# A change to a kernel

A Trainium2 kernel in Tile for eight cores. Each change is traced through the code before it is run; then its result is given, and at the end why.

## The inputs

From the reference program:

~~~python
kernel_name = 'mk_sandwich_d1_jaxref_r4_da796e'
~~~

The reference program's inputs, by name, type and shape, before any split over the cores:

~~~text
L0_attn_x: bfloat16 [8, 512, 512]
L0_attn_w_attn: bfloat16 [512, 1536]
L0_attn_b_attn: bfloat16 [1536]
L0_attn_w_proj: bfloat16 [512, 512]
L0_attn_b_proj: bfloat16 [512]
L0_ffn_w_fc: bfloat16 [2048, 512]
L0_ffn_w_proj: bfloat16 [512, 2048]
~~~

## The kernel

This version passes the check below.

~~~python
from contextlib import ExitStack
from concourse import mybir, bass
from concourse.libnrt import PhysicalAddress, get_dma_mask_from_physical, logical_to_physical_core_id
BF = mybir.dt.bfloat16
F32 = mybir.dt.float32
I32 = mybir.dt.int32
ACT = mybir.ActivationFunctionType
ALU = mybir.AluOpType
AX = mybir.AxisListType
ET = mybir.EngineType
T, E, H, HD, F = 512, 512, 16, 32, 2048
NT = T // 128
NE = E // 128
BUSY = (ET.PE, ET.Activation, ET.DVE, ET.Pool)
GROUPS = [list(range(8))]
ROOT_E = 22.625
V_SCALE = ROOT_E / E ** 0.5
def input_shard_spec():
    a = ("core_a", "core_b", "hbm")
    return {
        "L0_attn_x": (a, None, None),
        "L0_ffn_w_fc": (a, None),
        "L0_ffn_w_proj": (None, a),
    }
def kernel(tc, ins, outs):
    nc = tc.nc
    out = outs[0]
    V, S, G, PE = nc.vector, nc.scalar, nc.gpsimd, nc.tensor
    with ExitStack() as es:
        sb = es.enter_context(tc.sbuf_pool(name="sb", bufs=1))
        wk = es.enter_context(tc.sbuf_pool(name="wk", bufs=3))
        ps = es.enter_context(tc.psum_pool(name="ps", bufs=1))
        xin = ins["L0_attn_x"][0].rearrange("(i p) e -> p i e", p=128)
        wa = ins["L0_attn_w_attn"].rearrange("(c p) (w e) -> p c w e", p=128, w=3)
        x = [sb.tile([128, E], BF, name=f"x{i}") for i in range(NT)]
        wqk = [sb.tile([128, NE, 2, 256], BF, name=f"wqk{k}") for k in range(2)]
        wfc = sb.tile([128, 2, E], BF, name="wfc")
        wpj = sb.tile([128, NE, 256], BF, name="wpj")
        wv = sb.tile([128, NE, E], BF, name="wv")
        wo = sb.tile([128, NE, E], BF, name="wo")
        nc.sync.dma_start(out=x[0][:], in_=xin[:, 0, :])
        nc.scalar.dma_start(out=x[1][:], in_=xin[:, 1, :])
        nc.sync.dma_start(out=wqk[0][:, :, 0, :], in_=wa[:, :, 0, 0:256])
        nc.scalar.dma_start(out=wqk[0][:, :, 1, :], in_=wa[:, :, 1, 0:256])
        nc.sync.dma_start(out=wfc[:], in_=ins["L0_ffn_w_fc"].rearrange("(q p) d -> p q d", p=128))
        nc.sync.dma_start(out=wpj[:], in_=ins["L0_ffn_w_proj"].rearrange("(c p) h -> p c h", p=128))
        nc.sync.dma_start(out=wv[:], in_=wa[:, :, 2, :])
        nc.sync.dma_start(out=x[2][:], in_=xin[:, 2, :])
        nc.sync.dma_start(out=x[3][:], in_=xin[:, 3, :])
        nc.sync.dma_start(out=wqk[1][:, :, 0, :], in_=wa[:, :, 0, 256:512])
        nc.sync.dma_start(out=wqk[1][:, :, 1, :], in_=wa[:, :, 1, 256:512])
        nc.sync.dma_start(out=wo[:], in_=ins["L0_attn_w_proj"].rearrange("(c p) e -> p c e", p=128))
        ba = ins["L0_attn_b_attn"]
        bv = sb.tile([128, E], BF, name="bv")
        bqk_r = sb.tile([8, 128], BF, name="bqk_r")
        bo = sb.tile([1, E], BF, name="bo")
        es.enter_context(tc.manual_schedule(engines={ET.PE, ET.Activation, ET.DVE, ET.Pool}))
        wsrc = sb.tile([128, 512], BF, name="wsrc")
        V.memset(wsrc[:], 0.0)
        ident = sb.tile([128, 128], BF, name="ident")
        G.memset(ident[:], 0.0)
        G.affine_select(ident[:], ident[:], [[-1, 128]], ALU.not_equal, 1.0, base=0, channel_multiplier=1)
        nhalf = sb.tile([128, 8], F32, name="nhalf")
        G.memset(nhalf[:], -0.5)
        G.dma_start(out=bqk_r[:], in_=ba[0:1024].rearrange("(g p) -> g p", p=128))
        ones_f = sb.tile([128, 128], F32, name="ones_f")
        ones_b = sb.tile([128, 128], BF, name="ones_b")
        vaug = sb.tile([128, NT, H, HD + 1], BF, name="vaug")
        hT = [sb.tile([128, 16, 128], BF, name=f"hT{j}") for j in range(NT)]
        warm = ps.tile([128, 512], F32, name="warm", tag="mm", bufs=2)
        for _ in range(10):
            PE.matmul(warm[:], lhsT=wsrc[:, 0:128], rhs=wsrc[:], start=True, stop=True)
        def rsqrt(dst, src):
            G.tensor_tensor(dst, src, nhalf[:, 0:src.shape[-1]], ALU.pow)
        def transpose4(src4):
            t = ps.tile([128, 4, 128], BF, name="tp", tag="av", bufs=2)
            for c in range(4):
                PE.transpose(t[:, c, :], src4(c), ident[:])
            return t
        xnT = sb.tile([128, NE, T], BF, name="xnT")
        mv = sb.tile([128, NT, 2], F32, name="mv1")
        ve = sb.tile([128, NT], F32, name="ve1")
        r1 = [sb.tile([128, 1], F32, name=f"r1_{k}") for k in range(NT)]
        sums = sb.tile([128, 2], F32, name="sums")
        junk = sb.tile([128, 1024], BF, name="junk")
        xn = {}
        def ln_stats(i):
            st = wk.tile([128, 6], F32, name="st")
            V.bn_stats(st[:], x[i][:])
            V.bn_aggr(mv[:, i, :], st[:])
            V.tensor_scalar(ve[:, i:i + 1], mv[:, i, 1:2], 1e-5, None, ALU.add)
            rsqrt(r1[i][:], ve[:, i:i + 1])
        def ln_stats_act(i):
            S.activation(junk[:, 0:E], x[i][:], ACT.Copy, accum_out=sums[:, 0:1])
            S.activation(junk[:, 0:E], x[i][:], ACT.Square, accum_out=sums[:, 1:2])
        def ln_stats_act2(i):
            V.tensor_scalar(mv[:, i, 0:1], sums[:, 0:1], 1.0 / E, None, ALU.mult)
            m2 = wk.tile([128, 1], F32, name="m2")
            V.scalar_tensor_tensor(m2[:], mv[:, i, 0:1], 1.0, mv[:, i, 0:1], ALU.mult, ALU.mult)
            V.tensor_scalar(mv[:, i, 1:2], sums[:, 1:2], 1.0 / E, 1e-5, ALU.mult, ALU.add)
            V.tensor_tensor(ve[:, i:i + 1], mv[:, i, 1:2], m2[:], ALU.subtract)
            rsqrt(r1[i][:], ve[:, i:i + 1])
        def ln_apply(i):
            xn[i] = wk.tile([128, E], BF, name="xn", bufs=4)
            V.tensor_scalar(xn[i][:], x[i][:], mv[:, i, 0:1], r1[i][:], ALU.subtract, ALU.mult)
        def x_T(i, copy):
            t = transpose4(lambda c: xn[i][:, c * 128:(c + 1) * 128])
            copy(xnT[:, :, i * 128:(i + 1) * 128], t[:])
        def v_proj(i):
            p = ps.tile([128, E], F32, name="mm", tag="mm", bufs=2)
            for c in range(NE):
                PE.matmul(p[:], lhsT=xnT[:, c, i * 128:(i + 1) * 128], rhs=wv[:, c, :], start=c == 0, stop=c == NE - 1)
            V.scalar_tensor_tensor(vaug[:, i, :, 0:HD], p[:].rearrange("p (h d) -> p h d", d=HD), V_SCALE,
                                   bv[:].rearrange("p (h d) -> p h d", d=HD), ALU.mult, ALU.add)
        asum = sb.tile([128, 2], F32, name="asum")
        every_s = sb.tile([128, 8, 2], F32, name="every_s")
        bqk = sb.tile([128, 4, 2], F32, name="bqk")
        w1r = sb.tile([128, NE, 256], BF, name="w1r")
        w2r = sb.tile([128, 2, E], BF, name="w2r")
        ln_stats_act(1)
        ln_stats(0)
        ln_stats_act2(1)
        ln_apply(0)
        ln_apply(1)
        G.dma_start(out=bv[:], in_=ba[1024:1536].partition_broadcast(128))
        G.dma_start(out=bo[:], in_=ins["L0_attn_b_proj"][:].rearrange("(o e) -> o e", o=1))
        G.memset(vaug[:, :, :, HD:HD + 1], ROOT_E)
        G.memset(ones_f[:], 1.0)
        G.memset(ones_b[:], 1.0)
        x_T(0, S.copy)
        x_T(1, S.copy)
        tb = ps.tile([128, 8], BF, name="tb", tag="mm", bufs=2)
        PE.transpose(tb[:], bqk_r[:], ident[0:8, 0:8])
        V.tensor_copy(bqk[:], tb[:].rearrange("p (w g) -> p g w", w=2))
        S.activation(junk[:], wfc[:].rearrange("p c o -> p (c o)"), ACT.Abs, accum_out=asum[:, 0:1])
        S.activation(junk[:], wpj[:].rearrange("p c o -> p (c o)"), ACT.Abs, accum_out=asum[:, 1:2])
        with tc.collective(replica_groups=GROUPS, shared_outs=[every_s[:]], sems=1) as cc:
            cc.remote_dma_broadcast_einops(every_s[:], asum[:], remote_sem=cc.sems[0], repeat="R p f -> S p R f")
            cc.wait_inc(cc.sems[0], 16, acquire=[every_s[:]])
        qk = [sb.tile([128, 4, 2, 256], BF, name=f"qk{k}") for k in range(2)]
        O = [sb.tile([128, 2, E], BF, name=f"O{j}") for j in range(2)]
        ri_all = sb.tile([128, 16, 2, 2], F32, name="ri_all")
        def qk_proj(half, g):
            p = ps.tile([128, 2, 256], F32, name="mm", tag="mm", bufs=2)
            for which in range(2):
                w = wqk[g // 2][:, :, which, (g % 2) * 128:(g % 2 + 1) * 128]
                for c in range(NE):
                    PE.matmul(p[:, which, :], lhsT=w[:, c, :], rhs=xnT[:, c, half * 256:half * 256 + 256], start=c == 0, stop=c == NE - 1)
            V.tensor_tensor(qk[half][:, g], p[:], bqk[:, g, :].unsqueeze(2).to_broadcast([128, 2, 256]), ALU.add)
        class Unit:
            def __init__(self, g, pr, half):
                self.g, self.pr, self.half = g, pr, half
                self.q0 = half * 256
                tiles = [(i, max(self.q0, i * 128)) for i in range(2 * half + 2)]
                self.chunks = [tiles] if half == 0 else [tiles[0:2], tiles[2:4]]
                self.pt = {}
            def scores(self, n):
                g, pr, q0 = self.g, self.pr, self.q0
                ch = self.chunks[n]
                sc = ps.tile([128, 2, 512], F32, name="sc", tag="sc", bufs=2)
                p = wk.tile([128, 2, 512], BF, name="pt", bufs=6)
                off = 0
                for i, t0 in ch:
                    w = q0 + 256 - t0
                    for hh in range(2):
                        a = 32 * (2 * pr + hh)
                        PE.matmul(sc[:, hh, off:off + w], lhsT=qk[i // 2][a:a + 32, g, 1, (i % 2) * 128:(i % 2 + 1) * 128],
                                  rhs=qk[self.half][a:a + 32, g, 0, t0 - q0:256], start=True, stop=True, tile_position=(a, 0))
                    self.pt[i] = (p, off, t0)
                    off += w
                S.activation(p[:, :, 0:off], sc[:, :, 0:off], ACT.Exp)
                for i, t0 in ch:
                    if i * 128 >= q0:
                        o = self.pt[i][1]
                        G.affine_select(p[:, :, o:o + 128], p[:, :, o:o + 128], [[0, 2], [1, 128]], ALU.is_ge, 0.0, base=0, channel_multiplier=-1)
            def values(self):
                g, pr, half = self.g, self.pr, self.half
                bank = ps.tile([128, 512], F32, name="av", tag="av", bufs=2)
                av = bank[:, 0:4 * HD + 4].rearrange("p (j h d) -> p j h d", j=2, h=2)
                for _ in range(2):
                    PE.matmul(bank[:, 256:512], lhsT=wsrc[:, 0:128], rhs=wsrc[:, 0:256], start=True, stop=True)
                for jj in range(2):
                    j = 2 * half + jj
                    for hh in range(2):
                        for i in range(j + 1):
                            p, o, t0 = self.pt[i]
                            o += j * 128 - t0
                            PE.matmul(av[:, jj, hh, :], lhsT=p[:, hh, o:o + 128], rhs=vaug[:, i, 4 * g + 2 * pr + hh, :], start=i == 0, stop=i == j)
                ri = ri_all[:, half * 8 + 2 * g + pr]
                V.reciprocal(ri, av[:, :, :, HD])
                c0 = 128 * g + 64 * pr
                V.tensor_tensor(O[half][:, :, c0:c0 + 64].rearrange("p j (h d) -> p j h d", d=HD), av[:, :, :, 0:HD],
                                ri.unsqueeze(3).to_broadcast([128, 2, 2, HD]), ALU.mult)
        cnt = sb.tile([128, 1], F32, name="cnt")
        flag = sb.tile([1, 1], I32, name="flag")
        def count_safe():
            lo = wk.tile([128, 64], F32, name="lo", bufs=1)
            f = ri_all[:].rearrange("p u j h -> p (u j h)")
            V.tensor_scalar(lo[:], f, 2.0 ** -60, None, ALU.is_gt)
            V.scalar_tensor_tensor(lo[:], f, 2.0 ** 60, lo[:], ALU.is_lt, ALU.mult, accum_out=cnt[:])
        def set_flag():
            n = ps.tile([1, 1], F32, name="n", tag="av", bufs=2)
            PE.matmul(n[:], lhsT=cnt[:], rhs=ones_f[:, 0:1], start=True, stop=True)
            V.tensor_scalar(flag[:], n[:], 64.0 * 128 - 0.5, None, ALU.is_lt)
        def attention_true_max():
            for h in range(H):
                g, a = h // 4, 32 * (h % 4)
                for j in range(NT):
                    w = (j + 1) * 128
                    sc = ps.tile([128, 2, 512], F32, name="sc", tag="sc", bufs=2)
                    for i in range(j + 1):
                        PE.matmul(sc[:, 0, i * 128:(i + 1) * 128], lhsT=qk[j // 2][a:a + 32, g, 0, (j % 2) * 128:(j % 2 + 1) * 128],
                                  rhs=qk[i // 2][a:a + 32, g, 1, (i % 2) * 128:(i % 2 + 1) * 128], start=True, stop=True, tile_position=(a, 0))
                    s = wk.tile([128, E], F32, name="zz", bufs=2)
                    V.tensor_copy(s[:, 0:w], sc[:, 0, 0:w])
                    G.affine_select(s[:, w - 128:w], s[:, w - 128:w], [[-1, 128]], ALU.is_ge, -3e38, base=0, channel_multiplier=1)
                    nm = wk.tile([128, 1], F32, name="nmu")
                    V.tensor_reduce(nm[:], s[:, 0:w], axis=AX.X, op=ALU.max)
                    V.tensor_scalar(nm[:], nm[:], -1.0, None, ALU.mult)
                    p = wk.tile([128, 2, 512], BF, name="pt", bufs=6)
                    S.activation(p[:, 0, 0:w], s[:, 0:w], ACT.Exp, bias=nm[:])
                    t = ps.tile([128, 4, 128], BF, name="tp", tag="av", bufs=2)
                    for i in range(j + 1):
                        PE.transpose(t[:, i, :], p[:, 0, i * 128:(i + 1) * 128], ident[:])
                    V.tensor_copy(p[:, 1, 0:w], t[:].rearrange("p i t -> p (i t)")[:, 0:w])
                    av = ps.tile([128, HD + 1], F32, name="av1", tag="av", bufs=2)
                    for i in range(j + 1):
                        PE.matmul(av[:], lhsT=p[:, 1, i * 128:(i + 1) * 128], rhs=vaug[:, i, h, :], start=i == 0, stop=i == j)
                    ri = wk.tile([128, 1], F32, name="mu2")
                    V.reciprocal(ri[:], av[:, HD:HD + 1])
                    V.tensor_scalar(O[j // 2][:, j % 2, h * HD:(h + 1) * HD], av[:, 0:HD], ri[:], None, ALU.mult)
        gam = sb.tile([128, 2], F32, name="gam")
        thr = sb.tile([128, 2], F32, name="thr")
        nthr = sb.tile([128, 2], F32, name="nthr")
        w1m = sb.tile([128, 1024], BF, name="w1m")
        w2m = sb.tile([128, 1024], BF, name="w2m")
        csm = sb.tile([128, 4], F32, name="csm")
        w1T = sb.tile([128, 8, 1024], BF, name="w1T")
        w2T = sb.tile([128, 8, 1024], BF, name="w2T")
        cs8 = sb.tile([128, 8, 4], F32, name="cs8")
        csb = sb.tile([128, E], F32, name="csb")
        def w_transposes(n):
            if n < 2:
                t = transpose4(lambda c: wfc[:, n, c * 128:(c + 1) * 128])
                V.tensor_copy(w1r[:, :, n * 128:(n + 1) * 128], t[:])
            else:
                q = n - 2
                t = transpose4(lambda c: wpj[:, c, q * 128:(q + 1) * 128])
                V.tensor_copy(w2r[:, q, :].rearrange("p (c o) -> p c o", o=128), t[:])
        def gammas():
            tot = sb.tile([128, 2], F32, name="tot")
            V.tensor_reduce(tot[:], every_s[:].rearrange("p r f -> p f r"), axis=AX.X, op=ALU.add)
            pg = ps.tile([128, 2], F32, name="pg", tag="av", bufs=2)
            PE.matmul(pg[:], lhsT=ones_f[:], rhs=tot[:], start=True, stop=True)
            V.tensor_scalar(gam[:], pg[:], 1.0 / (F * E), None, ALU.mult)
            V.tensor_scalar(thr[:], gam[:], 1e-6, 0.5, ALU.add, ALU.mult)
            V.tensor_scalar(nthr[:], thr[:], -1.0, None, ALU.mult)
        def ternary(k, src, dst):
            f = src[:].rearrange("p c o -> p (c o)")
            lt = wk.tile([128, 1024], BF, name="lt", bufs=1)
            V.tensor_scalar(lt[:], f, nthr[:, k:k + 1], None, ALU.is_lt)
            V.scalar_tensor_tensor(dst[:], f, thr[:, k:k + 1], lt[:], ALU.is_gt, ALU.subtract)
        def my_colsum():
            pc = ps.tile([128, 4], F32, name="pc", tag="av", bufs=2)
            for c in range(4):
                for q in range(2):
                    PE.matmul(pc[:, c:c + 1], lhsT=w2m[:, q * 512 + c * 128:q * 512 + c * 128 + 128], rhs=ones_b[:, 0:1], start=q == 0, stop=q == 1)
            V.tensor_copy(csm[:], pc[:])
        def colsum():
            cs = sb.tile([128, 4], F32, name="cs")
            V.tensor_reduce(cs[:], cs8[:].rearrange("p r c -> p c r"), axis=AX.X, op=ALU.add)
            dg = sb.tile([128, 4, 128], F32, name="dg")
            pcs = ps.tile([128, E], F32, name="pcs", tag="mm", bufs=2)
            for c in range(4):
                V.tensor_scalar(dg[:, c, :], ident[:], cs[:, c:c + 1], None, ALU.mult)
                PE.matmul(pcs[:, c * 128:(c + 1) * 128], lhsT=ones_f[:], rhs=dg[:, c, :], start=True, stop=True)
            V.tensor_copy(csb[:], pcs[:])
        x1 = [sb.tile([128, E], F32, name=f"x1_{j}") for j in range(NT)]
        mr = [sb.tile([128, 1], F32, name=f"mr{j}") for j in range(NT)]
        x2 = [sb.tile([128, E], BF, name=f"x2_{j}") for j in range(NT)]
        x2T = [sb.tile([128, NE, 128], BF, name=f"x2T{j}") for j in range(NT)]
        def stats(src):
            st = wk.tile([128, 6], F32, name="st")
            V.bn_stats(st[:], src)
            m = wk.tile([128, 2], F32, name="m")
            V.bn_aggr(m[:], st[:])
            return m
        def bridge(j, tag="mm"):
            t = transpose4(lambda c: O[j // 2][:, j % 2, c * 128:(c + 1) * 128])
            oT = wk.tile([128, NE, 128], BF, name="oT")
            V.tensor_copy(oT[:], t[:])
            yield
            p = ps.tile([128, E], F32, name="mm", tag=tag, bufs=2)
            for c in range(NE):
                PE.matmul(p[:], lhsT=oT[:, c, :], rhs=wo[:, c, :], start=c == 0, stop=False)
            PE.matmul(p[:], lhsT=ones_b[0:1, :], rhs=bo[:], start=False, stop=True)
            m = stats(p[:])
            v = wk.tile([128, 1], F32, name="v")
            V.tensor_scalar(v[:], m[:, 1:2], 1e-5, None, ALU.add)
            r = wk.tile([128, 1], F32, name="r")
            rsqrt(r[:], v[:])
            yield
            V.scalar_tensor_tensor(x1[j][:], p[:], r[:], x[j][:], ALU.mult, ALU.add)
            V.tensor_tensor(mr[j][:], m[:, 0:1], r[:], ALU.mult)
            m = stats(x1[j][:])
            v = wk.tile([128, 1], F32, name="v")
            V.tensor_scalar(v[:], m[:, 1:2], 1.0 + 1e-6, 1e-11, ALU.mult, ALU.add)
            r = wk.tile([128, 1], F32, name="r")
            rsqrt(r[:], v[:])
            yield
            V.tensor_scalar(x2[j][:], x1[j][:], m[:, 0:1], r[:], ALU.subtract, ALU.mult)
            yield
            t = transpose4(lambda c: x2[j][:, c * 128:(c + 1) * 128])
            V.tensor_copy(x2T[j][:], t[:])
            yield
        w1v = w1T[:].rearrange("p r (c q o) -> p r c q o", c=NE, q=2)
        w2v = w2T[:].rearrange("p r (q o) -> p r q o", q=2)
        res = [sb.tile([128, E], BF, name=f"res{j}") for j in range(NT)]
        h2 = {}
        def ffn1(j, half):
            if half == 0 and j not in h2:
                h2[j] = wk.tile([128, 16, 128], BF, name="h2", bufs=2)
            sc = ps.tile([128, 2, 512], F32, name="sc", tag="sc", bufs=2)
            for kk in range(8):
                k = half * 8 + kk
                for c in range(NE):
                    PE.matmul(sc[:, kk // 4, (kk % 4) * 128:(kk % 4 + 1) * 128], lhsT=w1v[:, k // 2, c, k % 2, :], rhs=x2T[j][:, c, :],
                              start=c == 0, stop=c == NE - 1)
            S.activation(hT[j][:, half * 8:half * 8 + 8, :], sc[:].rearrange("p b (k t) -> p (b k) t", t=128), ACT.Gelu, scale=gam[:, 0:1])
        def squares(j):
            for half in range(2):
                h = hT[j][:, half * 8:half * 8 + 8, :]
                V.tensor_tensor(h2[j][:, half * 8:half * 8 + 8, :], h, h, ALU.mult)
        acc = {}
        def sums(j):
            gr = ps.tile([128, 2], F32, name="gr", tag="av", bufs=2)
            for n, src in ((0, hT[j]), (1, h2[j])):
                for k in range(16):
                    PE.matmul(gr[:, n:n + 1], lhsT=src[:, k, :], rhs=ones_b[:, 0:1], start=k == 0, stop=k == 15)
            acc[j, 0] = gr
        def product(j):
            if (j, 1) not in acc:
                acc[j, 1] = ps.tile([128, E], F32, name="mm", tag="mm", bufs=2)
            for k in range(16):
                PE.matmul(acc[j, 1][:], lhsT=hT[j][:, k, :], rhs=w2v[:, k // 2, k % 2, :], start=k == 0, stop=k == 15)
        def finish(j):
            gr, p = acc[j, 0], acc[j, 1]
            nmu = wk.tile([128, 1], F32, name="nmu")
            V.tensor_scalar(nmu[:], gr[:, 0:1], -1.0 / F, None, ALU.mult)
            mu2 = wk.tile([128, 1], F32, name="mu2")
            V.tensor_scalar(mu2[:], nmu[:], nmu[:], -1e-6, ALU.mult, ALU.add)
            v = wk.tile([128, 1], F32, name="v")
            V.scalar_tensor_tensor(v[:], gr[:, 1:2], 1.0 / F, mu2[:], ALU.mult, ALU.subtract)
            r = wk.tile([128, 1], F32, name="r")
            rsqrt(r[:], v[:])
            z = wk.tile([128, E], F32, name="z", bufs=2)
            V.scalar_tensor_tensor(z[:], csb[:], nmu[:], p[:], ALU.mult, ALU.add)
            m = stats(z[:])
            cj = wk.tile([128, 1], F32, name="cj")
            V.tensor_scalar(cj[:], r[:], gam[:, 1:2], None, ALU.mult)
            c2 = wk.tile([128, 1], F32, name="c2")
            V.tensor_tensor(c2[:], cj[:], cj[:], ALU.mult)
            v2 = wk.tile([128, 1], F32, name="v2")
            V.tensor_scalar(v2[:], m[:, 1:2], c2[:], 1e-5, ALU.mult, ALU.add)
            r2 = wk.tile([128, 1], F32, name="r2")
            rsqrt(r2[:], v2[:])
            g = wk.tile([128, 1], F32, name="g")
            V.tensor_tensor(g[:], r2[:], cj[:], ALU.mult)
            nk = wk.tile([128, 1], F32, name="nk")
            V.scalar_tensor_tensor(nk[:], m[:, 0:1], g[:], mr[j][:], ALU.mult, ALU.add)
            zz = wk.tile([128, E], F32, name="zz", bufs=2)
            V.tensor_scalar(zz[:], z[:], g[:], nk[:], ALU.mult, ALU.subtract)
            V.tensor_tensor(res[j][:], zz[:], x1[j][:], ALU.add)
        units = {(g, pr, h): Unit(g, pr, h) for g in range(4) for pr in range(2) for h in range(2)}
        A = lambda g, pr: units[g, pr, 0]
        B = lambda g, pr: units[g, pr, 1]
        br = [bridge(j) for j in range(NT)]
        step = lambda j: next(br[j])
        qk_proj(0, 0)
        qk_proj(0, 1)
        A(0, 0).scores(0)
        A(0, 1).scores(0)
        ln_stats(2)
        ln_stats(3)
        V.tensor_scalar(bv[:], bv[:], V_SCALE, None, ALU.mult)
        v_proj(0)
        A(1, 0).scores(0)
        v_proj(1)
        A(1, 1).scores(0)
        A(0, 0).values()
        qk_proj(0, 2)
        A(0, 1).values()
        w_transposes(0)
        w_transposes(1)
        qk_proj(0, 3)
        A(2, 0).scores(0)
        A(1, 0).values()
        A(2, 1).scores(0)
        w_transposes(2)
        w_transposes(3)
        ln_apply(2)
        ln_apply(3)
        A(1, 1).values()
        A(3, 0).scores(0)
        x_T(2, S.copy)
        gammas()
        x_T(3, S.copy)
        A(3, 1).scores(0)
        A(2, 0).values()
        ternary(0, w1r, w1m)
        qk_proj(1, 0)
        A(2, 1).values()
        v_proj(2)
        B(0, 0).scores(0)
        A(3, 0).values()
        with tc.collective(replica_groups=GROUPS, shared_outs=[w1T[:], w2T[:], cs8[:]], sems=3) as cc:
            cc.remote_dma_broadcast_einops(w1T[:], w1m[:], remote_sem=cc.sems[0], repeat="R p f -> S p R f")
            ternary(1, w2r, w2m)
            B(0, 0).scores(1)
            A(3, 1).values()
            v_proj(3)
            B(0, 1).scores(0)
            step(0)
            qk_proj(1, 1)
            B(0, 1).scores(1)
            my_colsum()
            cc.remote_dma_broadcast_einops(w2T[:], w2m[:], remote_sem=cc.sems[1], repeat="R p f -> S p R f")
            cc.remote_dma_broadcast_einops(cs8[:], csm[:], remote_sem=cc.sems[2], repeat="R p f -> S p R f")
            cc.wait_inc(cc.sems[0], 16, acquire=[w1T[:]])
            cc.wait_inc(cc.sems[1], 16, acquire=[w2T[:]])
            cc.wait_inc(cc.sems[2], 16, acquire=[cs8[:]])
        B(0, 0).values()
        step(0)
        B(1, 0).scores(0)
        step(1)
        B(1, 0).scores(1)
        B(0, 1).values()
        qk_proj(1, 2)
        B(1, 1).scores(0)
        step(0)
        B(1, 1).scores(1)
        step(1)
        B(1, 0).values()
        step(0)
        B(2, 0).scores(0)
        qk_proj(1, 3)
        B(2, 0).scores(1)
        B(1, 1).values()
        step(1)
        B(2, 1).scores(0)
        step(0)
        B(2, 1).scores(1)
        B(2, 0).values()
        step(1)
        B(3, 0).scores(0)
        B(3, 0).scores(1)
        B(2, 1).values()
        step(1)
        B(3, 1).scores(0)
        B(3, 1).scores(1)
        B(3, 0).values()
        ffn1(0, 0)
        B(3, 1).values()
        count_safe()
        step(2)
        step(3)
        ffn1(0, 1)
        step(2)
        step(3)
        ffn1(1, 0)
        set_flag()
        step(2)
        step(3)
        ffn1(1, 1)
        step(2)
        step(3)
        product(0)
        unsafe = nc.values_load(flag[0:1, 0:1], min_val=0, max_val=1, engines=BUSY)
        with tc.If(unsafe != 0, preferred_fallthrough_block=True):
            attention_true_max()
            for j in range(NT):
                for _ in bridge(j, "sc"):
                    pass
            for j in range(2):
                ffn1(j, 0)
                ffn1(j, 1)
            product(0)
        step(2)
        step(3)
        squares(0)
        sums(0)
        squares(1)
        colsum()
        every = [sb.tile([128, 8, E], BF, name=f"every{j}") for j in range(NT)]
        ov = out.rearrange("b (j p) e -> p b j e", p=128)
        with tc.collective(replica_groups=GROUPS, shared_outs=[e[:] for e in every], sems=NT) as cc:
            def send(j):
                for arm in tc.SwitchCoreId([ET.Pool, ET.SP]):
                    rank = arm.logical % 8
                    chip = arm.logical - rank
                    phys = [logical_to_physical_core_id(chip + k, arm.node_id_4, trn_type="TRN2") for k in range(8)]
                    masks = [get_dma_mask_from_physical(phys[k], phys[0]) for k in range(8)]
                    if rank:
                        pa = PhysicalAddress.from_phys(phys[0], node_id=arm.node_id_4)
                        cc.remote_dma(every[j][:, rank, :], res[j][:], remote_sem=cc.sems[j], pid=pa.pnc, routing_id=pa.rid, dma_engine_mask=masks[rank])
                    else:
                        if j == 0:
                            cc.wait_entry_barrier(synchronizes=[every[k][:] for k in range(NT)])
                        nc.sync.dma_start(out=ov[:, 0, j, :], in_=res[j][:])
                        cc.wait_inc(cc.sems[j], sum(bin(m).count("1") for m in masks[1:]), acquire=[every[j][:]])
                        nc.sync.dma_start(out=ov[:, 1:8, j, :], in_=every[j][:, 1:8, :])
            finish(0)
            send(0)
            ffn1(2, 0)
            ffn1(2, 1)
            product(1)
            sums(1)
            squares(2)
            finish(1)
            send(1)
            ffn1(3, 0)
            ffn1(3, 1)
            product(2)
            sums(2)
            squares(3)
            finish(2)
            send(2)
            sums(3)
            product(3)
            finish(3)
            send(3)
~~~

## The check

Each version is built for the chip and then run in the instruction-level simulator with its race detector on. The run must end, and the outputs must be finite and agree with the reference within bounds. A version can fail by a data race, a semaphore race, a deadlock, NaN or inf, wrong values, a read of memory that it has not written, or a refusal by the build. The simulator fills memory that was never written with NaN and refuses most reads of bytes that still belong to an earlier tile. Tile gives a tile its slot at its first write; tiles of one tag take their slots in the order in which the code first writes them, while other ready work may be reordered; a deadlock over slots is found when the kernel is built.

## Change 1, to the kernel above

~~~diff
--- before.py
+++ after.py
@@ -278,6 +278,7 @@
         x1 = [sb.tile([128, E], F32, name=f"x1_{j}") for j in range(NT)]
         mr = [sb.tile([128, 1], F32, name=f"mr{j}") for j in range(NT)]
         x2 = [sb.tile([128, E], BF, name=f"x2_{j}") for j in range(NT)]
+        oT = [sb.tile([128, NE, 128], BF, name=f"oT{j}") for j in range(NT)]
         x2T = [sb.tile([128, NE, 128], BF, name=f"x2T{j}") for j in range(NT)]
         def stats(src):
             st = wk.tile([128, 6], F32, name="st")
@@ -287,12 +288,11 @@
             return m
         def bridge(j, tag="mm"):
             t = transpose4(lambda c: O[j // 2][:, j % 2, c * 128:(c + 1) * 128])
-            oT = wk.tile([128, NE, 128], BF, name="oT")
-            V.tensor_copy(oT[:], t[:])
+            V.tensor_copy(oT[j][:], t[:])
             yield
             p = ps.tile([128, E], F32, name="mm", tag=tag, bufs=2)
             for c in range(NE):
-                PE.matmul(p[:], lhsT=oT[:, c, :], rhs=wo[:, c, :], start=c == 0, stop=False)
+                PE.matmul(p[:], lhsT=oT[j][:, c, :], rhs=wo[:, c, :], start=c == 0, stop=False)
             PE.matmul(p[:], lhsT=ones_b[0:1, :], rhs=bo[:], start=False, stop=True)
             m = stats(p[:])
             v = wk.tile([128, 1], F32, name="v")
@@ -374,7 +374,7 @@
         units = {(g, pr, h): Unit(g, pr, h) for g in range(4) for pr in range(2) for h in range(2)}
         A = lambda g, pr: units[g, pr, 0]
         B = lambda g, pr: units[g, pr, 1]
-        br = [bridge(j) for j in range(NT)]
+        br = [bridge(j, "mm" if j < 2 else "sc") for j in range(NT)]
         step = lambda j: next(br[j])
         qk_proj(0, 0)
         qk_proj(0, 1)
@@ -465,32 +465,36 @@
         step(2)
         step(3)
         ffn1(0, 1)
-        step(2)
-        step(3)
+        set_flag()
         ffn1(1, 0)
-        set_flag()
-        step(2)
-        step(3)
+        unsafe = nc.values_load(flag[0:1, 0:1], min_val=0, max_val=1, engines=BUSY)
+        squares(0)
         ffn1(1, 1)
-        step(2)
-        step(3)
         product(0)
-        unsafe = nc.values_load(flag[0:1, 0:1], min_val=0, max_val=1, engines=BUSY)
         with tc.If(unsafe != 0, preferred_fallthrough_block=True):
             attention_true_max()
             for j in range(NT):
                 for _ in bridge(j, "sc"):
-                    pass
+                    if j > 1:
+                        break
             for j in range(2):
                 ffn1(j, 0)
                 ffn1(j, 1)
+            squares(0)
             product(0)
         step(2)
         step(3)
-        squares(0)
+        squares(1)
+        product(1)
+        step(2)
+        step(3)
         sums(0)
-        squares(1)
         colsum()
+        step(2)
+        step(3)
+        sums(1)
+        step(2)
+        step(3)
         every = [sb.tile([128, 8, E], BF, name=f"every{j}") for j in range(NT)]
         ov = out.rearrange("b (j p) e -> p b j e", p=128)
         with tc.collective(replica_groups=GROUPS, shared_outs=[e[:] for e in every], sems=NT) as cc:
@@ -513,13 +517,11 @@
             send(0)
             ffn1(2, 0)
             ffn1(2, 1)
-            product(1)
-            sums(1)
-            squares(2)
             finish(1)
             send(1)
             ffn1(3, 0)
             ffn1(3, 1)
+            squares(2)
             product(2)
             sums(2)
             squares(3)
~~~

### Trace

1. The diff, hunk by hunk:
 - New `oT = [sb.tile([128, NE, 128], BF, ...)]`: four persistent SBUF tiles replace the rotating `wk` tile `oT`.
 - `bridge` writes and reads `oT[j]`.
 - `br` gives bridges 2 and 3 PSUM tag `sc` instead of `mm`.
 - Before the If: the second, third and fourth step pairs of bridges 2 and 3 go; `set_flag()` and `values_load` come earlier; `squares(0)` is added.
 - In the If: bridges 2 and 3 stop after their first yield; `squares(0)` is added.
 - After the If: `squares(1)`, `product(1)`, `sums(0)`, `colsum()` and `sums(1)` are interleaved with four step pairs. Tags `mm`, `av` and `sc` are involved.
 - In the collective: `product(1)` and `sums(1)` go, and `squares(2)` moves behind `ffn1(3, 1)`.

2. `oT`. Each tile takes 4 × 128 × 2 = 1024 bytes per partition. Four are 4 KiB against three buffers of 1 KiB before, so growth is 1 KiB. The writer is `V.tensor_copy(oT[j][:], t[:])` in the first generator segment, and the reader is the matmul `lhsT=oT[j][:, c, :]` in the second. For j = 0 and j = 3 alike the write precedes the read under the same name. Closed.

3. Does each bridge still run five segments? Bridge 2 steps once after `count_safe()`, then four times after the If: matmul and statistics, x1, x2, x2T. Five in total, with four yields between and one at the end, so `next` never raises StopIteration. `x2T[2]` is written before `ffn1(2, 0)` reads it.

4. Could the unsafe branch leave bridges 2 and 3 stale? `attention_true_max()` rewrites all of O. `for _ in bridge(j, "sc")` with `if j > 1: break` runs only the transpose and the copy into `oT[j]`. The outer generator's second segment then reads the new `oT[2]`, since the buffer is shared. Bridges 0 and 1 run to the end and rewrite x1, mr, x2 and x2T. `ffn1(0..1)`, `squares(0)` and `product(0)` are repeated; `squares(1)` comes after the If, so it sees the final `hT[1]`. The data flow closes.

5. Flag. `set_flag()` follows `count_safe()`, which writes `cnt`; `values_load` reads `flag` after it. `ri_all` is complete because `B(3, 1).values()` stands before `count_safe()`. The `n` tile on `av` is read at once by the `is_lt` line. Closed.

6. `squares(0)` earlier: `h2[0]` is made in `ffn1(0, 0)`, and `hT[0]` is complete after `ffn1(0, 1)`. `h2` has `bufs=2`; the third tile is first written by `squares(2)`, after `sums(0)` read the first. Closed.

7. Tag `sc`, `bufs=2`. The second segments of bridges 2 and 3 take one slot each. Their last reader is `V.scalar_tensor_tensor(x1[j][:], p[:], ...)` in the third segment, which runs at the next step pair with no `sc` tile first written between. The next `sc` user is `ffn1(2, 0)`. Closed.

8. Tag `mm`, `bufs=2`, from `product(0)` on. First writes in code order:
 - `product(0)`: `acc[0, 1]`, slot one. The If's second `product(0)` finds `(0, 1)` in `acc` and reuses it.
 - `product(1)`: `acc[1, 1]`, slot two, now before the collective.
 - `colsum()`: `pcs = ps.tile([128, E], F32, name="pcs", tag="mm", bufs=2)`, the third.
 Which slot can `pcs` take? The only read of `acc[0, 1]` is in `finish(0)`: `V.scalar_tensor_tensor(z[:], csb[:], nmu[:], p[:], ALU.mult, ALU.add)`. The only read of `acc[1, 1]` is the same line in `finish(1)`. Both stand after `colsum()`.

9. Can `finish(0)` run before `pcs` gets its slot? Its `z` line also reads `csb`, whose only writer is `V.tensor_copy(csb[:], pcs[:])` at the end of `colsum()`. So the matmul into `pcs` needs a release by the `z` line; the `z` line needs `csb`; `csb` needs `pcs`. This is a true data cycle, independent of how the engines are ordered. `finish(1)` needs `csb` in the same way, so neither slot can be freed.

10. Check against the earlier order: `product(0)` took one slot, `colsum()` the other, and `pcs` was released by the `csb` copy. `product(1)` came after `finish(0)`. At most two `mm` tiles were live. The hoisted `product(1)` is what makes three. Moving the bridges to `sc` removed their own use of `mm`, but `pcs` still carries `tag="mm"`.

11. Tag `av`, `bufs=2`, after the If. `sums(0)` takes `gr` for j = 0, held until `finish(0)` reads `gr[:, 0:1]` and `gr[:, 1:2]`. `sums(1)` takes `gr` for j = 1, held until `finish(1)`. Then the last step pair calls `transpose4`, whose `tp` tile is the third on `av`. It needs the release from `finish(0)`, yet `V.tensor_copy(x2T[j][:], t[:])` stands before `finish(0)` in the VectorE order fixed by `tc.manual_schedule`. VectorE's queue is strict FIFO, as the Trainium skill states in "PSUM — Partial Sum Buffer". The copy waits for the transposes, they wait for the slot, and the slot waits for a VectorE line behind the copy. This is a second cycle.

12. Remaining places. `squares(2)` behind `ffn1(3, 1)` still precedes `sums(2)`. `product(2)` comes after `finish(0)` and `finish(1)`, so it would find a free `mm` slot if the code got that far. The wait counts of the sends are untouched.

13. Weighing. The data flow through `oT[j]`, the flag and the If holds. The `mm` cycle is certain on every schedule, because no ordering lets `csb` exist before `pcs` has a slot; the `av` cycle adds to it under the fixed VectorE order. Slots are resolved when the kernel is built, so the forecast is a deadlock over PSUM slots reported at the build, before any value is computed.

Verdict before the run: it deadlocks (chance of passing: 3 in 100).

### Result

The version deadlocked.

~~~text
concourse.bass_interp.DeadlockException: Deadlock detected!
Tile pcs_3057 (needed by I-3059, InstMatmult from kernel.py::276) is waiting for a slot of tag 'mm' of pool 'ps' (bufs=2); all of that tag's slots are held by mm_1128, mm_2984.
If the tiles on a line above must be live at the same time, raise bufs= for their tag or give some of them another tag.
Core 0, ins I-3061, InstMatmult from kernel.py::276 deadlocked waiting for instruction I-3059, InstMatmult from kernel.py::276 to start in instruction I-3061
Core 0, ins I-3063, InstMatmult from kernel.py::276 deadlocked waiting for instruction I-3061, InstMatmult from kernel.py::276 to start in instruction I-3063
Core 0, ins I-3066, InstTensorCopy from kernel.py::277 deadlocked waiting for instruction I-3059, InstMatmult from kernel.py::276 to complete in instruction I-3066
Core 0, ins I-3066, InstTensorCopy from kernel.py::277 deadlocked waiting for instruction I-3061, InstMatmult from kernel.py::276 to complete in instruction I-3066
Core 0, ins I-3066, InstTensorCopy from kernel.py::277 deadlocked waiting for instruction I-3065, InstMatmult 
~~~

## Trying a fix

Step 9 found it: `pcs_3057` waits on `mm` with `bufs=2`; `mm_1128` and `mm_2984` fit the accumulators of `product(0)` and `product(1)`. `pcs` needs another tag, since `mm` is full; `sc` is free there. Step 11's `av` cycle needs `sums(1)` behind the last step pair.

~~~diff
--- before.py
+++ after.py
@@ -271,5 +271,5 @@
             V.tensor_reduce(cs[:], cs8[:].rearrange("p r c -> p c r"), axis=AX.X, op=ALU.add)
             dg = sb.tile([128, 4, 128], F32, name="dg")
-            pcs = ps.tile([128, E], F32, name="pcs", tag="mm", bufs=2)
+            pcs = ps.tile([128, E], F32, name="pcs", tag="sc", bufs=2)
             for c in range(4):
                 V.tensor_scalar(dg[:, c, :], ident[:], cs[:, c:c + 1], None, ALU.mult)
@@ -493,7 +493,7 @@
         step(2)
         step(3)
-        sums(1)
         step(2)
         step(3)
+        sums(1)
         every = [sb.tile([128, 8, E], BF, name=f"every{j}") for j in range(NT)]
         ov = out.rearrange("b (j p) e -> p b j e", p=128)
~~~

The x1 lines of bridges 2 and 3 release both `sc` slots before `colsum()`, and the `csb` copy releases `pcs` before `ffn1(2, 0)`. On `av` only the first `gr` is held while the two `tp` tiles take the other slot in turn; the second `gr` follows. `pcs` fills 2 KiB of a 4 KiB slot, so PSUM does not grow. What remains is a hidden fault around the If or the reused free slot, which seems unlikely. Chance of passing: 88 in 100.

The patched version passed the check.

The run confirms that the two hunks together end the deadlock and the outputs agree with the reference; it was not run on a chip. Neither hunk was run alone, so the `av` cycle stays unproven by a run. The patch cures the fault for the check and keeps the hoisted `product(1)`. It gives up `sums(1)` ahead of the last step pair. The try says that `pcs` needs another tag, which is stricter than the code asks: with `colsum()` moved in front of `product(1)`, `pcs` could stay on `mm`, because the `csb` copy would free its slot for the second accumulator. That order was not run.

## Why change 1 failed

The deciding rule is that a tag has `bufs=` slots, its tiles are first written in code order, and a slot comes free only after the last use of its tile. Before the change, `product(1)` stood behind `finish(0)`, so `colsum()` met one held `mm` slot and its own tile was freed by the `csb` copy. `sums(1)` stood there too, behind every bridge transpose.

On a chip. The build stops while the instructions are being ordered, so no program exists and nothing reaches a chip.

The trace in hindsight. The forecast was right, and by the real cause. Steps 8 and 9 decided it, and both hold.

The second fault, in step 11, follows from the code, but the printed part of the message does not show it, and no run had that cycle alone. The patched version lacks it, since `sums(1)` there follows the last step pair. The failing result did not settle the `oT[j]`, flag and If steps, as the build stopped first. The patched version keeps those lines and passes, which bears them out as far as the check's inputs reach.

To carry over. When the first write of a long-lived tile is hoisted above that of another tile of the same tag, count at each first write the earlier tiles of that tag whose last use is still to come. Then check whether a reader that would free a slot needs data computed through the waiting tile, or stands behind the waiting work in a fixed engine order.
